# A change to a kernel

A Trainium2 kernel in raw Bass. Each change is traced through the code before it is run; then its result is given, and at the end why.

## The inputs

The reference program's inputs, by name, type and shape:

~~~text
L0_attn_x: float32 [2, 2048, 256]
L0_attn_ln_g: float32 [256]
L0_attn_ln_b: float32 [256]
L0_attn_W_in: float32 [256, 1024]
L0_attn_conv_w: float32 [512, 1, 4]
L0_attn_conv_b: float32 [512]
L0_attn_W_b: float32 [512, 16]
L0_attn_W_c: float32 [512, 16]
L0_attn_W_delta: float32 [512, 512]
L0_attn_b_delta: float32 [512]
L0_attn_log_A: float32 [512, 16]
L0_attn_Dp: float32 [512]
L0_attn_W_out: float32 [512, 256]
L0_ffn_rW1: float32 [256, 512]
L0_ffn_rb1: float32 [512]
L0_ffn_rW2: float32 [512, 4]
L0_ffn_rb2: float32 [4]
L0_ffn_We1: float32 [4, 256, 1024]
L0_ffn_be1: float32 [4, 1024]
L0_ffn_We2: float32 [4, 1024, 256]
L0_ffn_be2: float32 [4, 256]
L1_attn_Wq: float32 [256, 256]
L1_attn_bq: float32 [256]
L1_attn_Wk: float32 [256, 256]
L1_attn_bk: float32 [256]
L1_attn_Wv: float32 [256, 256]
L1_attn_bv: float32 [256]
L1_attn_Wo: float32 [256, 256]
L1_attn_bo: float32 [256]
L1_attn_Wqs: float32 [3, 16]
L1_attn_bqs: float32 [3]
L1_attn_Wks: float32 [3, 16]
L1_attn_bks: float32 [3]
L1_attn_Wvs: float32 [3, 16]
L1_attn_bvs: float32 [3]
L1_attn_temp: float32 []
L1_ffn_W1: float32 [256, 1024]
L1_ffn_b1: float32 [1024]
L1_ffn_W2: float32 [1024, 256]
L1_ffn_b2: float32 [256]
~~~

## The kernel

This version passes the check below. Parts that the changes do not touch are left out, as marked.

~~~python
from contextlib import ExitStack
import numpy as np
import concourse.bass as bass
from concourse import mybir
F32 = mybir.dt.float32
BF16 = mybir.dt.bfloat16
I32 = mybir.dt.int32
ALU = mybir.AluOpType
ACT = mybir.ActivationFunctionType
AX = mybir.AxisListType
P = 128
B, L, D = 2, 2048, 256
TOK = B * L
CH = 512
NCH = TOK // CH
CB = L // CH
TT = CH // P
KD = D // P
DI = 2 * D
DB = DI // P
NS = 16
TAPS = 4
NE = 4
RB = 2 * D // P
HB = 4 * D // P
# ... lines 26 to 36 left out
def at_least(engine, semaphore, value):
    if not (isinstance(value, int) and value <= 0):
        engine.wait_ge(semaphore, value)
# ... lines 40 to 44 left out
    def step(last, alone=False):
# ... lines 46 to 54 left out
        last = nc.vector.bn_stats(stats[:, i, :], src[:, i, :])
    step(last, alone=True)
    for i in range(n):
        last = nc.vector.bn_aggr(mv[:, i, :], stats[:, i, :])
# ... lines 59 to 68 left out
        last = nc.vector.tensor_scalar(dst[:, i, :], src[:, i, :], mv[:, i, 0:1], r[:, i:i + 1],
                                       ALU.subtract, ALU.mult)
# ... lines 71 to 76 left out
        last = nc.vector.bn_stats(stats[:, i, :], src[:, i, :])
# ... lines 78 to 80 left out
        last = nc.vector.bn_aggr(mv[:, i, :], stats[:, i, :])
    last.then_inc(steps, 1)
def norm_apply(nc, done, src, dst, tmp):
    r, shift = tmp[5], tmp[6]
    for i in range(src.shape[1]):
        last = nc.scalar.activation(dst[:, i, :], src[:, i, :], ACT.Identity, scale=r[:, i:i + 1],
                                    bias=shift[:, i:i + 1])
# ... lines 88 to 124 left out
        self.ident = sb("ident", [P, P])
# ... lines 126 to 161 left out
def negate(nc, dve, sh, src, use, u):
# ... lines 163 to 165 left out
    nc.vector.tensor_scalar(sh.neg[:], src, -1.0, None, ALU.mult).then_inc(s["max_read"], 1)
# ... lines 167 to 172 left out
def stage_values(nc, sh, j, b, hd):
    nc.gpsimd.tensor_copy(sh.vh[:, j, :, 0:HD], sh.v_all[:, bass.ds(b * KT, KT), bass.ds(hd * HD, HD)])\
# ... lines 175 to 178 left out
SLOT_OF_UP = [6, 7, 8, 9, 10, 11, 14, 15]
C_RING = 2
# ... lines 181 to 187 stand in the diff
            return ctx.enter_context(nc.sbuf_tensor(name, shape, dt))
        def sem(name):
            return ctx.enter_context(nc.semaphore(name))
        ident = sh.ident
# ... lines 192 to 194 left out
        w_delta = sb("w_delta", [P, DB, DI])
        w_bc3 = sb("w_bc3", [P, DB, 3 * 2 * NS])
        w_out = sb("w_out", [P, DB, D])
        cols = sb("cols", [P, a["cols"].shape[1]])
# ... lines 199 to 211 left out
        def col(name, i=0):
            k = COL_AT[name] + i
            return cols[:, k:k + 1]
        xn_tok = sb("xn_tok", [P, TT, D])
        xnT = sb("xnT", [P, KD, CH])
        halo = sb("halo", [P, DB, TAPS - 1])
        edge = sb("edge", [P, TAPS - 1, DB, TAPS - 1])
        xb = sh.vals[:, 2 * CH * DB:3 * CH * DB].rearrange("p (b t) -> p b t", b=DB)
        deltas_at = [blocks_of[:, 2 * CH * DB:3 * CH * DB].rearrange("p (b t) -> p b t", b=DB),
                     sh.vals[:, 3 * CH * DB:].rearrange("p (b t) -> p b t", b=DB)]
        soft_own = sb("soft", [P, DB, CH])
        dus_at = [blocks_of[:, 3 * CH * DB:].rearrange("p (b t) -> p b t", b=DB), soft_own]
        gate = sb("gate", [P, DB, CH])
# ... lines 225 to 229 left out
        bc_f = sb("bc_f", [6 * NS, CH])
# ... lines 231 to 254 left out
        def spare_of(c):
            return dus_at[(c + 1) % 2] if c + 2 < chunks else soft_own
# ... lines 257 to 265 left out
        ln_tmp = ln_buffers(sb, "ln")
# ... lines 267 to 275 stand in the diff
        s = {n: sem(n) for n in names}
# ... lines 277 to 281 left out
        order = [("router", i) for i in range(RB)] + [("logits", 0)]
        order += [("up", e, i) for e in range(NE) for i in range(HB)]
        for name, n in (("x2T", 2), ("vT", 2), ("v_tok", 2), ("q", 2), ("k", 2), ("cross", 2)):
            order += [(name, i) for i in range(n)]
        use = {key: i for i, key in enumerate(order)}
# ... lines 287 to 301 left out
            last.then_inc(side_full[place(key)[0]], 1)
# ... lines 303 to 309 stand in the diff
            return FIRST_X[e] if first(c) else 4 + e % 2
        def delta_bank(c, m):
            return FIRST_DELTA[m] if first(c) else 5
        def upto(c):
            return c if not isinstance(c, int) else min(c, chunks)
# ... lines 315 to 317 left out
        def inside(c):
            return not isinstance(c, int) or 0 <= c < chunks
# ... lines 320 to 328 left out
        W_SMALL, W_MAMBA = 16 * len(small_loads), 16 * len(mamba_loads)
        W_MOE = 16 * (len(moe_loads) + len(moe_rows))
        @block.sync
        def _(sp):
# ... lines 333 to 344 left out
            def store_c(c):
                sp.wait_ge(s["bc_copied"], c + 1)
                sp.dma_start(scr["c"][bass.ds(c * NS, NS), :], bc_f[NS:2 * NS, :]).then_inc(s["c_stored"], 16)
            def load_w1(c, e):
                if e >= 2:
                    wait_full(sp, c, ("up", e - 2, HB - 1))
                elif not isinstance(c, int) or c > 0:
                    wait_full(sp, c - 1, ("up", e + 2, HB - 1))
# ... lines 353 to 421 left out
            def first_loads():
                for name, n in (("q", 2), ("k", 2), ("kb", 1)):
                    sp.wait_ge(s[name + "_stored"], 16 * n * CB)
                sp.wait_ge(sh.sems["setup"], 2)
                load_stack(sp, sh, scr, 0, 0)
            def more_loads():
# ... lines 428 to 430 left out
                sp.wait_ge(s["y_added"], chunks * NS)
                sp.wait_ge(s["v_stored"], 16 * CB)
# ... lines 433 to 437 left out
            for t, src in mamba_loads:
                sp.dma_start(t, src).then_inc(s["w_mamba"], 16)
# ... lines 440 to 450 left out
        def _(pe):
            mm = nc.tensor.matmul
            begun, quota = [0], [0]
            def start_head(k):
                first = sh.sems
# ... lines 456 to 458 left out
                if k == TURN_0:
                    pe.wait_ge(first["max_ready"], 1)
                    nc.tensor.transpose(ps[0:KT, START_BANK, 0:P], sh.row_max[:], ident[:]).then_inc(first["max_mm"], 1)
# ... lines 462 to 470 left out
                last.then_inc(first["max_mm"], 1)
# ... lines 472 to 476 left out
            def broadcast(c, n):
# ... lines 478 to 480 left out
                mm(ps[:, 2 + n % 2, :], sel[:, n:n + 1].to_broadcast([6 * NS, P]), bc3_at[c % 2][:], start=True, stop=True)\
                    .then_inc(s["b_mm"], 1)
# ... lines 483 to 488 stand in the diff
                for k in range(KD):
                    for i in range(TT):
                        last = nc.tensor.transpose(ps[:, 4 + k, i * P:(i + 1) * P],
                                                   xn_tok[:, i, k * P:(k + 1) * P], ident[:])
                last.then_inc(s["xn_turned"], 1)
            def project_x(c, blocks):
                if first(c):
                    pe.wait_ge(s["w_x"], 16)
                at_least(pe, s["x1T_ready"], c - 1)
                for e in blocks:
                    if e < 2 or first(c):
                        pe.wait_ge(s["xnT_ready"], c * KD + KD)
                    else:
                        pe.wait_ge(s["conv_steps"], c * CONV_STEPS + CONV_STEPS // 2)
                    for k in range(KD):
                        last = mm(ps[:, x_bank(c, e), :], w_in[:, k, e * P:(e + 1) * P], xnT[:, k, :],
                                  start=k == 0, stop=k == KD - 1)
                    last.then_inc(s["xbr_mm"], 1)
            def project_z(c):
                pe.wait_ge(s["xnT_ready"], c * KD + KD)
                pe.wait_ge(s["abs_ready"], (c + 1) * DB)
                at_least(pe, s["r_ready"], c)
                for e in range(DB):
                    if e >= 2:
                        pe.wait_ge(s["gate_ready"], c * DB + e - 1)
                    for k in range(KD):
# ... lines 515 to 523 stand in the diff
                              start=k == 0, stop=k == DB - 1)
                last.then_inc(s["bc_mm"], 1)
            def project_delta(c, m):
                if m == 0 and not first(c):
                    pe.wait_ge(s["bc_copied"], c + 1)
                elif not first(c):
                    pe.wait_ge(s["abs_ready"], c * DB + m)
                for k in range(DB):
                    last = mm(ps[:, delta_bank(c, m), :], w_delta[:, k, m * P:(m + 1) * P], xb[:, k, :],
                              start=k == 0, stop=k == DB - 1)
                last.then_inc(s["delta_mm"], 1)
            def project_out(c):
                pe.wait_ge(s["g_ready"], c + 1)
# ... lines 537 to 546 left out
                last.then_inc(s["out_mm"], 1)
            def turn_x1(c):
                pe.wait_ge(s["ln1_done"], c + 1)
                pe.wait_ge(s["gate_ready"], upto(c + 2) * DB)
# ... lines 551 to 555 left out
                last.then_inc(s["x1_turned"], 1)
            def router(c):
                pe.wait_ge(s["x1T_ready"], c + 1)
# ... lines 559 to 565 left out
                wait_read(pe, c, ("router", RB - 1))
# ... lines 567 to 572 left out
            def turn_weights(c):
                pe.wait_ge(s["router_steps"], c * 8 + 8)
# ... lines 575 to 578 left out
            def base(c):
                pe.wait_ge(s["cwT_ready"], c + 1)
                pe.wait_ge(s["abs_ready"], upto(c + 3) * DB)
# ... lines 582 to 598 left out
            def down(c, e, pair, parts=(0, 1)):
                at = 2 * e + pair
                if 0 in parts:
                    pe.wait_ge(w2_loaded[e % 2], 16 * (c * 2 + e // 2 + 1))
                    if at == 0:
                        at_least(pe, s["kadd_read"], c * KD)
                        pe.wait_ge(s["conv_steps"], upto(c + 3) * CONV_STEPS)
# ... lines 606 to 666 left out
            def add_keys(c, i):
                pe.wait_ge(s["cross_steps"], c + 1)
                if inside(i + 1):
                    pe.wait_ge(s["conv_steps"], (i + 2) * CONV_STEPS)
                if inside(i):
                    pe.wait_ge(s["gate_ready"], (i + 1) * DB)
                if inside(i - 1):
                    pe.wait_ge(s["x1T_ready"], i)
# ... lines 675 to 678 left out
            def key_bias(c, i):
# ... lines 680 to 683 left out
                mm(ps[0:NH, 4, :], bqs[:], cross_of(c), start=True, stop=True).then_inc(s["kb_mm"], 1)
            def iteration(i):
                f, m, q = i + 1, i - 1, i - 2
                if isinstance(i, int) and i == 1:
                    pe.wait_ge(s["w_moe"], W_MOE)
# ... lines 689 to 694 stand in the diff
                        if inside(i):
                            broadcast(i, 1)
# ... lines 697 to 756 left out
                    if n == 11:
                        next_b(i, n)
# ... lines 759 to 765 stand in the diff
                                pe.wait_ge(s["kadd_read"], (q + 1) * KD)
                            project_bc(f)
# ... lines 768 to 774 stand in the diff
                    if n in (14, 15):
                        if n == 14:
# ... lines 777 to 779 left out
                        if n == 14 and inside(m):
# ... lines 781 to 786 stand in the diff
            pe.wait_ge(s["setup_dve"], 5)
            iterations(pe, iteration)
        @block.scalar
        def _(act):
            fn = nc.scalar.activation
            def decays(c, n, blocks=range(DB)):
                for m in blocks:
# ... lines 794 to 796 left out
                    fn(decay[:, n % 2, m, :], deltas_at[c % 2][:, m, :], ACT.Exp,
                       scale=neg_a[:, n * DB + m:n * DB + m + 1]).then_inc(s["decay_ready"], 1)
            def y_begin(c):
                at_least(act, s["g_ready"], c)
                act.wait_ge(s["xb_ready"], (c + 1) * DB)
                for m in range(DB):
                    fn(y[:, m, :], xb[:, m, :], ACT.Copy, scale=col("d_skip", m)).then_inc(s["y_begun"], 1)
            def gates(c):
                for e in range(DB):
                    act.wait_ge(s["z_mm"], c * DB + e + 1)
                    fn(gate[:, e, :], ps[:, 4 + e % 2, :], ACT.Silu).then_inc(s["gate_ready"], 1)
            def copy_xn(c):
                act.wait_ge(s["xn_turned"], c + 1)
                at_least(act, s["z_mm"], c * DB)
                for k in range(KD):
# ... lines 812 to 818 stand in the diff
                    act.wait_ge(s["xbr_mm"], c * DB + e + 1)
# ... lines 820 to 834 stand in the diff
                    act.wait_ge(s["xb_ready"], (c + 1) * DB)
# ... lines 836 to 839 left out
                src = ps[:, delta_bank(c, m), :]
                fn(deltas_at[c % 2][:, m, :], src, ACT.Identity, bias=col("b_delta", m)).then_inc(s["pre_ready"], 1)
                fn(dus_at[c % 2][:, m, :], src, ACT.Abs, bias=col("b_delta", m)).then_inc(s["abs_ready"], 1)
            def soft_exp(c, i):
                soft = dus_at[c % 2][:, 2 * i:2 * i + 2]
                act.wait_ge(s["abs_ready"], c * DB + 2 * i + 2)
                fn(soft, soft, ACT.Exp, scale=-1.0).then_inc(s["soft_ready"], 1)
            def soft_log(c, i):
                soft = dus_at[c % 2][:, 2 * i:2 * i + 2]
                act.wait_ge(s["soft_ready"], c * 4 + 2 * i + 1)
                fn(soft, soft, ACT.Ln, bias=1.0).then_inc(s["soft_ready"], 1)
# ... lines 851 to 863 left out
            def copy_cw(c):
                act.wait_ge(s["cw_turned"], c + 1)
                at_least(act, s["base_mm"], 2 * c)
                fn(cwT[:].rearrange("e s p -> e (s p)"), ps[0:NE, 4, :], ACT.Copy).then_inc(s["cwT_ready"], 1)
            def copy_x1(c):
                act.wait_ge(s["x1_turned"], c + 1)
                fn(x1T[:], ps[:, 4:6, :], ACT.Copy).then_inc(s["x1T_ready"], 1)
# ... lines 871 to 876 left out
            def logit_exps(c):
                act.wait_ge(s["router_steps"], c * 8 + 2)
                fn(lexp[:], lg[:], ACT.Exp).then_inc(s["lexp_ready"], 1)
# ... lines 880 to 900 left out
            def copy_qk(c, name, m):
                j, dst = (0, q_f) if name == "q" else (1, k_f)
                if name == "q" and m == 0:
                    act.wait_ge(s["bc_steps"], 5 * (c + 3 if not isinstance(c, int) else min(c + 3, chunks)))
# ... lines 905 to 908 left out
            def copy_cross(c):
                act.wait_ge(s["delta_ready"], 2 * (c + 3) if not isinstance(c, int) else 2 * min(c + 3, chunks))
# ... lines 911 to 915 left out
            def scale_bias(c):
                act.wait_ge(s["kb_mm"], c + 1)
                act.wait_ge(s["cross_steps"], c + 1)
                fn(bias_of(c), ps[0:NH, 4, :], ACT.Copy, scale=temp[0:NH, :]).then_inc(s["kb_scaled"], 1)
            def iteration(i):
# ... lines 921 to 923 left out
                for n in range(NS):
# ... lines 925 to 944 left out
                    if n == 3:
# ... lines 946 to 956 left out
                            copy_x1(m)
# ... lines 958 to 988 stand in the diff
                        for j in range(2 * NE):
# ... lines 990 to 995 left out
                    if n == 8 and inside(q):
# ... lines 997 to 1003 stand in the diff
            norm0(0)
# ... lines 1005 to 1007 left out
        def _(dve):
# ... lines 1009 to 1015 left out
            def start_head(k):
                first = sh.sems
# ... lines 1018 to 1022 left out
                if k == PAIR * KT:
                    dve.wait_ge(first["max_ready"], 1)
                dve.wait_ge(first["max_mm"], k + 1)
                v.tensor_reduce(sh.tile_max[:, row, half:half + 1],
                                ps[:, START_BANK:START_BANK + PAIR, :].rearrange("p a n -> p (a n)"),
                                AX.X, ALU.max).then_inc(first["max_read"], 1)
                if k == PAIR * KT - 1:
                    row_maxima(nc, dve, sh, PAIR * KT)
# ... lines 1031 to 1036 stand in the diff
                    for j in range(2):
                        e = 2 * pair + j
                        if tap == 0:
                            dve.wait_ge(s["tap_ready"], c * DB + e + 1)
                        else:
                            dve.wait_ge(s["conv_steps"], c * CONV_STEPS + pair * 2 * (TAPS - 1) + 2 * (tap - 1) + j + 1)
                        v.scalar_tensor_tensor(xb[:, e, back:], ps[:, x_bank(c, e), 0:CH - back], col("conv_w", tap * DB + e),
                                               xb[:, e, back:], ALU.mult, ALU.add).then_inc(s["conv_steps"], 1)
            def split_bc(c):
                dve.wait_ge(s["bc_copied"], c + 1)
# ... lines 1047 to 1049 left out
                v.tensor_copy(bc3[:], bc_f[:]).then_inc(steps, 1)
                dve.wait_ge(steps, c * 5 + 1)
                v.tensor_tensor(bc_rest, bc_f[:], bc3[:], ALU.subtract).then_inc(steps, 1)
# ... lines 1053 to 1056 left out
                v.tensor_tensor(bc3[4 * NS:, :], bc_rest[4 * NS:, :], bc_mid[4 * NS:, :],
                                ALU.subtract).then_inc(steps, 1)
# ... lines 1059 to 1066 stand in the diff
            def b_times(c, n, m):
                if n == 0:
# ... lines 1069 to 1071 left out
                at_least(dve, s["h_ready"], (c * NS + n) * DB + m)
                v.tensor_tensor(ps[:, 0, :], dus_at[c % 2][:, m, :], ps[:, 2 + n % 2, :], ALU.mult).then_inc(s["bx_ready"], 1)
# ... lines 1074 to 1079 stand in the diff
                dve.wait_ge(s["bx_ready"], DB * (c * NS + n) + m + 1)
                v.tensor_tensor_scan(h[:, n % 2, m, :], decay[:, n % 2, m, :], ps[:, 0, :],
                                     state[:, n, m:m + 1], ALU.mult, ALU.add).then_inc(s["h_ready"], 1)
            def keep_state(c, n):
                dve.wait_ge(s["h_ready"], (c * NS + n + 1) * DB)
                v.tensor_reduce(state[:, n, :], h[:, n % 2, :, CH - 1:CH].to_broadcast([P, DB, 2]), AX.X, ALU.max)\
                    .then_inc(s["state_kept"], 1)
            def clear_state(c):
                dve.wait_ge(s["h_ready"], c * NS * DB)
                v.memset(state[:], 0.0).then_inc(s["state_cleared"], 1)
# ... lines 1090 to 1096 stand in the diff
                dve.wait_ge(s["residual_loaded"], 16 * (c + 1))
                v.scalar_tensor_tensor(x1_tok[:], residual, 2.0,
                                       ps[:, 4:6, :].rearrange("p a (s n) -> p (a s) n", n=D),
                                       ALU.mult, ALU.add).then_inc(s["r_ready"], 1)
                dve.wait_ge(s["r_ready"], c + 1)
                norm_stats(nc, dve, s["ln1_steps"], c, x1_tok[:], ln_tmp, s["passed_dve"])
            def logits(c):
                steps = s["router_steps"]
# ... lines 1105 to 1112 left out
            def weigh(c):
                steps = s["router_steps"]
                dve.wait_ge(s["lexp_ready"], c + 1)
                v.tensor_reduce(lmax[:], lexp[:], AX.X, ALU.add).then_inc(steps, 1)
# ... lines 1117 to 1119 left out
                v.tensor_tensor(prob[:], lexp[:], lmax[:].unsqueeze(2).to_broadcast([P, TT, NE]),
                                ALU.mult).then_inc(steps, 1)
# ... lines 1122 to 1135 left out
            def base(c):
                dve.wait_ge(s["down_read"], c * 2 * NE + 6)
                for j in (1, 0):
                    dve.wait_ge(s["base_mm"], 2 * c + 2 - j)
                    rows = x1_tok[:, 2 * j:2 * j + 2, :].rearrange("p s n -> p (s n)")
                    v.tensor_tensor(rows, ps[:, 4 + j, :], rows, ALU.add).then_inc(s["base_read"], 1)
            def down(c, e, pair):
                at = 2 * e + pair
                dve.wait_ge(s["down_mm"], c * 2 * NE + at + 1)
                if e == 0:
                    dve.wait_ge(s["x1_turned"], c + 1)
                    dve.wait_ge(s["router_steps"], c * 8 + 8)
# ... lines 1148 to 1160 left out
            def crossed(c):
                for i in range(2):
                    wait_read(dve, c, ("cross", i))
                v.tensor_tensor(cross_of(c), cross_of(c), xc, ALU.mult).then_inc(s["cross_steps"], 1)
# ... lines 1165 to 1184 left out
            def iteration(i):
                f, m, q = i + 1, i - 1, i - 2
                if isinstance(i, int) and i == 1:
                    dve.wait_ge(s["w_moe"], W_MOE)
                    v.tensor_scalar(wqs[CX_AT:, :], wqs[CX_AT:, :], -1.0, None, ALU.mult).then_inc(s["signs_set"], 1)
                    v.tensor_scalar(bqs[CX_AT:, :], bqs[CX_AT:, :], -1.0, None, ALU.mult).then_inc(s["signs_set"], 1)
                for n in range(NS):
                    if n == 0 and inside(i) and i > 0 and i % CB == 0:
                        clear_state(i)
                    if inside(i):
                        for blk in range(2):
                            b_times(i, n, blk)
                            scan(i, n, blk)
                    if n == 12 and inside(i + 2):
                        norm0_stats(i + 2)
                    if n == 5 and inside(q):
# ... lines 1201 to 1207 stand in the diff
                    if n == 14 and inside(f):
                        deltas(f, 0)
# ... lines 1210 to 1215 left out
                    if inside(i):
                        for blk in range(2, DB):
# ... lines 1218 to 1231 left out
                        keys(q)
                    if n == 0 and isinstance(i, int) and i == chunks:
# ... lines 1234 to 1243 stand in the diff
                        down(m, 2, 1)
                    if n == 14 and inside(f):
                        deltas(f, 1)
                    for _ in range(START.get((i, n), 0) if isinstance(i, int) else 0):
                        start_head(begun[0])
# ... lines 1249 to 1255 stand in the diff
            v.memset(powers[:, 1], -0.5).then_inc(s["powers_set"], 1)
            v.memset(powers[:, 2], -1.0).then_inc(s["powers_set"], 1)
# ... lines 1258 to 1262 left out
            v.tensor_scalar(neg_a[:], neg_a[:], -1.0, None, ALU.mult).then_inc(s["setup_dve"], 1)
# ... lines 1264 to 1266 left out
        def _(pool):
            def times_c(c, n):
                pool.wait_ge(c_loaded[n % C_RING], 16 * (c * (NS // C_RING) + n // C_RING + 1))
                pool.wait_ge(s["h_ready"], (c * NS + n + 1) * DB)
                if (c + 1) % CB:
                    pool.wait_ge(s["state_kept"], (c - c // CB) * NS + n + 1)
                for m in range(DB):
                    last = nc.gpsimd.tensor_tensor(h[:, n % 2, m, :], h[:, n % 2, m, :],
                                                   c_sb[:, n % C_RING, :], ALU.mult)
                last.then_inc(s["hc_ready"], 1)
            def add_y(c, n):
                pool.wait_ge(s["hc_ready"], c * NS + n + 1)
                if n == 0:
# ... lines 1280 to 1286 stand in the diff
                pool.wait_ge(s["g_ready"], chunks)
# ... lines 1288 to 1290 left out
                pool.wait_ge(sh.sems["v_loaded"], 16)
# ... lines 1292 to 1302 stand in the diff
                                            cols[:, k:k + DB].unsqueeze(2).to_broadcast([P, DB, TAPS - 1 - tap]),
                                            ALU.mult).then_inc(steps, 1)
                for tap in range(1, TAPS - 1):
                    pool.wait_ge(steps, at + TAPS + tap - 2)
# ... lines 1307 to 1320 stand in the diff
                steps, at = s["parts_steps"], c * 8 + 4 * i
# ... lines 1322 to 1339 left out
            def scale(name, c):
# ... lines 1341 to 1343 left out
                nc.gpsimd.tensor_tensor(ve, mv[:, :, 1], powers[:, 0], ALU.add).then_inc(scaled, 1)
                nc.gpsimd.tensor_tensor(half, mv[:, :, 0], powers[:, 2], ALU.mult).then_inc(scaled, 1)
# ... lines 1346 to 1348 left out
                nc.gpsimd.tensor_tensor(shift, half, r, ALU.mult).then_inc(scaled, 1)
            def iteration(i):
                f, m, q = i + 1, i - 1, i - 2
                for n in range(NS):
# ... lines 1353 to 1358 left out
                    if n == 12 and inside(i + 2):
# ... lines 1360 to 1368 stand in the diff
                    if 4 <= n < 8 and inside(q):
# ... lines 1370 to 1376 left out
def earlier(i):
    if i < 0:
        return i
    back = 1
# ... lines 1381 to 1383 left out
def attention_ffn(nc, a, scr, out, sh, heads=HEADS, chunks=NCH):
    with ExitStack() as ctx:
# ... lines 1386 to 1389 left out
        ident = sh.ident
# ... lines 1391 to 1412 left out
        ps = ctx.enter_context(nc.psum_tensor("ps2", [P, 8, CH], F32))
# ... lines 1414 to 1459 left out
        def _(pe):
            mm = nc.tensor.matmul
# ... lines 1462 to 1478 left out
            def turn_max(u):
                pe.wait_ge(s["max_ready"], u + 1)
                nc.tensor.transpose(ps[0:KT, next_slot(), 0:P], row_max[:], ident[:]).then_inc(s["max_mm"], 1)
# ... lines 1482 to 1590 left out
        def _(act):
            fn = nc.scalar.activation
# ... lines 1593 to 1601 left out
            def copy_values(u):
                act.wait_ge(s["av_mm"], (u + 1) * KT)
                fn(av[:], ps[:, AV_BANK, :], ACT.Copy).then_inc(s["av_copied"], 1)
            def copy_o(c):
                act.wait_ge(s["o_turned"], c + 1)
                fn(oT[:], ps[:, 4:6, :], ACT.Copy).then_inc(s["oT_ready"], 1)
            def copy_x3(c):
                act.wait_ge(s["x3_turned"], c + 1)
                at_least(act, s["up_mm"], c * HB)
                fn(x3T[:], ps[:, 4:6, :], ACT.Copy).then_inc(s["x3T_ready"], 1)
            def hidden(c):
                at_least(act, s["down_mm"], c)
                for i in range(HB):
                    act.wait_ge(s["up_mm"], c * HB + i + 1)
# ... lines 1616 to 1636 left out
        def _(dve):
# ... lines 1638 to 1669 left out
            def stage_o(c, chunk):
                at_least(dve, s["o_turned"], c)
                v.tensor_copy(o_tok[:], o_all[:, bass.ds(chunk * TT, TT), :]).then_inc(s["o_staged"], 1)
            def norm3(c):
# ... lines 1674 to 1677 left out
                v.tensor_tensor(x3[:], ps[:, 4:6, :].rearrange("p a (s n) -> p (a s) n", n=D),
                                x3b[:], ALU.add).then_inc(s["r_ready"], 1)
                dve.wait_ge(s["r_ready"], c + 1)
# ... lines 1681 to 1716 left out
        def _(pool):
# ... lines 1718 to 1726 left out
            with pool.Fori(0, chunks // 2) as r:
                for j in range(2):
                    c = 2 * r + j
                    pool.wait_ge(x2_loaded[j], 16 * (r + 1))
                    nc.gpsimd.tensor_tensor(x3b[:], xr[:, j], bo[:].unsqueeze(1).to_broadcast([P, TT, D]),
                                            ALU.add).then_inc(s["bias_added"], 1)
                    pool.wait_ge(s["ln3_steps"], (c + 1) * LN_STEPS)
# ... lines 1734 to 1741 stand in the diff
    _n += _width
N_COLS = _n
def lay_out(i):
    def blocks(w):
        return np.ascontiguousarray(w.reshape(-1, P, w.shape[1]).transpose(1, 0, 2))
    def column(b):
        return b.reshape(-1, P).T
# ... lines 1749 to 1763 stand in the diff
    bc = np.concatenate([i["L0_attn_W_b"], i["L0_attn_W_c"]] * 3, axis=1)
    a["w_bc3"], a["w_out"] = blocks(bc), blocks(i["L0_attn_W_out"])
    a["r_w1"], a["r_w2"] = blocks(i["L0_ffn_rW1"]), blocks(i["L0_ffn_rW2"])
    a["r_b2"] = i["L0_ffn_rb2"].reshape(1, NE)
    a["e_w1"] = np.stack([blocks(w) for w in i["L0_ffn_We1"]], axis=1)
    a["e_w2"] = np.stack([blocks(w) for w in i["L0_ffn_We2"]], axis=1)
    a["e_b2"] = i["L0_ffn_be2"]
    a["wqkv"] = np.stack([blocks(i["L1_attn_W" + n].T) for n in "qkv"], axis=1)
    wx = np.zeros((2, D, CX2), np.float32)
    xcols = np.zeros((2, CX2), np.float32)
# ... lines 1774 to 1817 left out
~~~

## The check

Each version is built for the chip and then run in the instruction-level simulator with its race detector on. The run must end, and the outputs must be finite and agree with the reference within bounds. A version can fail by a data race, a semaphore race, a deadlock, NaN or inf, wrong values, a read of memory that it has not written, or a refusal by the build. The simulator fills memory that was never written with NaN and refuses most reads of bytes that still belong to an earlier tile.

## Change 1, to the kernel above

~~~diff
--- before.py
+++ after.py
@@ -181,7 +181,9 @@
 DECAYS_LAST = (7, 9)
 SIDE = [6, 7, 1]
 FIRST_X = [4, 5, 6, 7]
-FIRST_DELTA = [0, 1, 6, 7]
+FIRST_DELTA = [0, 1, 2, 3]
+FIRST_BC = 4
+FIRST_Y = [1, 6, 7]
 def mamba_moe_qkv(nc, a, scr, sh, chunks=NCH):
     with ExitStack() as ctx:
         def sb(name, shape, dt=F32):
@@ -267,9 +269,9 @@
         powers = sb("powers", [P, 3, TT])
         ps = ctx.enter_context(nc.psum_tensor("ps1", [P, 8, CH], F32))
         names = """w_small w_x w_mamba w_moe setup_dve x_loaded residual_loaded ln0_steps xn_turned xnT_ready xbr_mm
-            tap_ready conv_steps halo_set edge_steps edge_added xb_ready z_mm gate_ready delta_mm bc_mm bc_copied pre_ready abs_ready
+            tap_ready conv_steps edge_steps edge_added xb_ready z_mm gate_ready delta_mm bc_mm bc_copied pre_ready relu_ready abs_ready
             soft_ready delta_ready du_ready bc_steps b_mm c_stored decay_ready bx_ready h_ready state_kept
-            hc_ready state_cleared y_begun y_added g_ready out_mm r_ready ln1_steps x1_turned x1T_ready router_steps lexp_ready
+            hc_ready state_cleared y_summed y_begun y_added g_ready out_mm r_ready ln1_steps x1_turned x1T_ready router_steps lexp_ready
             down_mm down_read ln2_steps k_steps cross_steps kadd_mm kadd_read kb_mm kb_scaled kb_steps
             parts_steps x2_stored v_stored
             q_stored k_stored kb_stored neg_ready powers_set ln0_scaled ln1_scaled ln2_scaled ln0_done ln1_done ln2_done cw_turned cwT_ready base_mm base_read signs_set passed_sp passed_pe passed_dve passed_pool""".split()
@@ -303,7 +305,9 @@
         def read(last, key):
             last.then_inc(side_free[place(key)[0]], 1)
         CONV_STEPS = (TAPS - 1) * DB
-        EDGE_STEPS = TAPS + 2
+        EDGE_STEPS = TAPS + 1
+        def edges(c):
+            return c - (c + CB - 1) // CB
         def first(c):
             return isinstance(c, int) and c == 0
         def x_bank(c, e):
@@ -483,6 +487,16 @@
             def next_b(i, n):
                 if inside(i):
                     broadcast(i, n + 1)
+            def sum_y(n):
+                pe.wait_ge(s["hc_ready"], n + 1)
+                if n == 0:
+                    pe.wait_ge(s["y_begun"], DB)
+                    pe.wait_ge(s["abs_ready"], DB)
+                    for m, at in enumerate(FIRST_Y):
+                        mm(ps[:, at, :], ident[:], y[:, m, :], start=True, stop=False)
+                for m, at in enumerate(FIRST_Y):
+                    last = mm(ps[:, at, :], ident[:], h[:, n % 2, m, :], start=False, stop=n == NS - 1)
+                last.then_inc(s["y_summed"], 1)
             def turn_xn(c):
                 pe.wait_ge(s["ln0_done"], c + 1)
                 at_least(pe, s["gate_ready"], c * DB)
@@ -515,9 +529,18 @@
                         last = mm(ps[:, 4 + e % 2, :], w_in[:, k, DI + e * P:DI + (e + 1) * P], xnT[:, k, :],
                                   start=k == 0, stop=k == KD - 1)
                     last.then_inc(s["z_mm"], 1)
+            def project_first():
+                pe.wait_ge(s["w_mamba"], W_MAMBA)
+                for k in range(DB):
+                    pe.wait_ge(s["xb_ready"], k + 1)
+                    for m in range(DB):
+                        last = mm(ps[:, delta_bank(0, m), :], w_delta[:, k, m * P:(m + 1) * P], xb[:, k, :],
+                                  start=k == 0, stop=k == DB - 1)
+                        if k == DB - 1:
+                            last.then_inc(s["delta_mm"], 1)
+                    last = mm(ps[0:6 * NS, FIRST_BC, :], w_bc3[:, k, :], xb[:, k, :], start=k == 0, stop=k == DB - 1)
+                last.then_inc(s["bc_mm"], 1)
             def project_bc(c):
-                if first(c):
-                    pe.wait_ge(s["w_mamba"], W_MAMBA)
                 for k in range(DB):
                     pe.wait_ge(s["xb_ready"], c * DB + k + 1)
                     last = mm(ps[0:6 * NS, 5, :], w_bc3[:, k, :], xb[:, k, :],
@@ -689,6 +712,8 @@
                     pe.wait_ge(s["signs_set"], 2)
                 for n in range(NS):
                     quota[0] = START.get((i, n), 0)
+                    if i == 1 and n == 0:
+                        sum_y(NS - 1)
                     if n == 0:
                         if inside(q):
                             down(q, NE - 1, 0)
@@ -759,7 +784,9 @@
                         if inside(m):
                             turn_weights(m)
                             up(m, 2, 1)
-                        if inside(f):
+                        if first(f):
+                            project_first()
+                        elif inside(f):
                             if inside(m):
                                 pe.wait_ge(s["down_read"], m * 2 * NE + 4)
                             if inside(q):
@@ -768,7 +795,7 @@
                     if n in (12, 13):
                         next_b(i, n)
                         for part in range(2):
-                            if inside(f):
+                            if inside(f) and not first(f):
                                 project_delta(f, 2 * (n - 12) + part)
                             if inside(m):
                                 down(m, 2, n - 12, (part,))
@@ -781,6 +808,8 @@
                             base(m)
                     if n == 15 and inside(f):
                         broadcast(f, 0)
+                    if i == 0 and n > 0:
+                        sum_y(n - 1)
                     while quota[0] > 0:
                         spare()
             pe.wait_ge(s["w_small"], W_SMALL)
@@ -812,7 +841,7 @@
                     fn(xnT[:, k, :], ps[:, 4 + k, :], ACT.Identity, scale=col("ln_g", k), bias=col("ln_b", k))\
                         .then_inc(s["xnT_ready"], 1)
             def copy_x(c, blocks):
-                act.wait_ge(s["edge_steps"], (c + 1) * EDGE_STEPS)
+                at_least(act, s["edge_steps"], edges(c + 1) * EDGE_STEPS)
                 at_least(act, s["y_begun"], c * DB)
                 at_least(act, s["du_ready"], c * 2)
                 for e in blocks:
@@ -820,15 +849,41 @@
                     fn(halo[:, e, :], ps[:, x_bank(c, e), CH - TAPS + 1:], ACT.Copy)
                     fn(xb[:, e, :], ps[:, x_bank(c, e), :], ACT.Identity, scale=col("conv_w", (TAPS - 1) * DB + e),
                        bias=col("conv_b", e)).then_inc(s["tap_ready"], 1)
+            def first_blocks():
+                def silu(e):
+                    act.wait_ge(s["conv_steps"], (e + 1) * (TAPS - 1))
+                    fn(xb[:, e, :], xb[:, e, :], ACT.Silu).then_inc(s["xb_ready"], 1)
+                copy_x(0, (0, 1))
+                silu(0)
+                copy_x(0, (2,))
+                silu(1)
+                copy_x(0, (3,))
+                silu(2)
+                silu(3)
+            def first_soft():
+                for m in range(DB):
+                    act.wait_ge(s["delta_mm"], m + 1)
+                    fn(dus_at[0][:, m, :], ps[:, delta_bank(0, m), :], ACT.Abs, bias=col("b_delta", m))\
+                        .then_inc(s["abs_ready"], 1)
+                copy_bc(0)
+                for i in range(2):
+                    soft_exp(0, i)
+                for i in range(2):
+                    soft = dus_at[0][:, 2 * i:2 * i + 2]
+                    act.wait_ge(s["soft_ready"], i + 1)
+                    fn(soft, soft, ACT.Ln, bias=1.0).then_inc(s["soft_ready"], 1)
             def silus(c):
-                act.wait_ge(s["edge_added"], c + 1)
+                if c % CB:
+                    act.wait_ge(s["edge_added"], edges(c + 1))
+                else:
+                    act.wait_ge(s["conv_steps"], (c + 1) * CONV_STEPS)
                 for e in range(DB):
                     fn(xb[:, e, :], xb[:, e, :], ACT.Silu).then_inc(s["xb_ready"], 1)
             def copy_bc(c):
                 act.wait_ge(s["bc_mm"], c + 1)
                 at_least(act, s["c_stored"], 16 * c)
                 at_least(act, s["bc_steps"], 5 * c)
-                fn(bc_f[:], ps[0:6 * NS, 5, :], ACT.Copy).then_inc(s["bc_copied"], 1)
+                fn(bc_f[:], ps[0:6 * NS, FIRST_BC if first(c) else 5, :], ACT.Copy).then_inc(s["bc_copied"], 1)
             def copy_delta(c, m):
                 act.wait_ge(s["delta_mm"], c * DB + m + 1)
                 if m == 0:
@@ -958,31 +1013,35 @@
                         if inside(i):
                             decays(i, 4, (2, 3))
                     if n == 4:
-                        if inside(f):
+                        if first(f):
+                            first_blocks()
+                        elif inside(f):
                             copy_x(f, (0, 1))
                         if inside(q):
                             copy_cross(q)
                     if n == 5:
                         if inside(m):
                             routers(m)
-                        if inside(f):
+                        if inside(f) and not first(f):
                             copy_x(f, (2, 3))
-                    if n == 8 and inside(f):
+                    if n == 8 and inside(f) and not first(f):
                         silus(f)
-                    if n == 12 and inside(f):
+                    if n == 12 and first(f):
+                        first_soft()
+                    if n == 12 and inside(f) and not first(f):
                         copy_delta(f, 0)
                         copy_delta(f, 1)
-                    if n == 13 and inside(f):
+                    if n == 13 and inside(f) and not first(f):
                         copy_delta(f, 2)
                         soft_exp(f, 0)
                         soft_log(f, 0)
                     if n == 13 and inside(i + 2) and not first(f):
                         norm0(i + 2)
-                    if n == 13 and inside(f):
+                    if n == 13 and inside(f) and not first(f):
                         copy_delta(f, 3)
                     if n == 1 and first(i):
                         norm0(1)
-                    if n == 14 and inside(f):
+                    if n == 14 and inside(f) and not first(f):
                         soft_exp(f, 1)
                         soft_log(f, 1)
                     if inside(m):
@@ -997,7 +1056,7 @@
                         scale_bias(q)
                     if n == 11 and inside(m):
                         copy_cw(m)
-                    if n == 11 and inside(f):
+                    if n == 11 and inside(f) and not first(f):
                         copy_bc(f)
             act.wait_ge(s["w_small"], W_SMALL)
             fn(neg_a[:], neg_a[:], ACT.Exp).then_inc(s["neg_ready"], 1)
@@ -1031,6 +1090,20 @@
             def norm0_stats(c):
                 dve.wait_ge(s["x_loaded"], 16 * (c + 1))
                 norm_stats(nc, dve, s["ln0_steps"], c, xn_tok[:], ln_tmp, s["passed_dve"])
+            def conv_first():
+                for e in range(DB):
+                    dve.wait_ge(s["tap_ready"], e + 1)
+                    for tap in range(TAPS - 1):
+                        back = TAPS - 1 - tap
+                        if tap > 0:
+                            dve.wait_ge(s["conv_steps"], e * (TAPS - 1) + tap)
+                        v.scalar_tensor_tensor(xb[:, e, back:], ps[:, x_bank(0, e), 0:CH - back],
+                                               col("conv_w", tap * DB + e), xb[:, e, back:], ALU.mult, ALU.add)\
+                            .then_inc(s["conv_steps"], 1)
+            def relu_first(m):
+                dve.wait_ge(s["abs_ready"], m + 1)
+                v.tensor_scalar(deltas_at[0][:, m, :], ps[:, delta_bank(0, m), :], col("b_delta", m), 0.0,
+                                ALU.add, ALU.max).then_inc(s["relu_ready"], 1)
             def conv(c, pair):
                 for tap in range(TAPS - 1):
                     back = TAPS - 1 - tap
@@ -1059,8 +1132,11 @@
             def deltas(c, i):
                 half = slice(2 * i, 2 * i + 2)
                 delta, soft = deltas_at[c % 2][:, half], dus_at[c % 2][:, half]
-                dve.wait_ge(s["pre_ready"], c * DB + 2 * i + 2)
-                dve.wait_ge(s["soft_ready"], c * 4 + 2 * i + 2)
+                if first(c):
+                    dve.wait_ge(s["relu_ready"], 2 * i + 2)
+                else:
+                    dve.wait_ge(s["pre_ready"], (c - 1) * DB + 2 * i + 2)
+                dve.wait_ge(s["soft_ready"], 3 + i if first(c) else c * 4 + 2 * i + 2)
                 v.scalar_tensor_tensor(delta, delta, 0.0, soft, ALU.max, ALU.add).then_inc(s["delta_ready"], 1)
                 dve.wait_ge(s["delta_ready"], c * 2 + i + 1)
                 v.tensor_tensor(soft, delta, xb[:, half], ALU.mult).then_inc(s["du_ready"], 1)
@@ -1074,6 +1150,8 @@
             def scan(c, n, m):
                 if m == 0:
                     at_least(dve, s["y_added"], c * NS + n - 1)
+                    if c * NS + n - 1 <= NS:
+                        at_least(dve, s["y_summed"], c * NS + n - 1)
                 if n == 0 and m == 0 and c > 0 and c % CB == 0:
                     dve.wait_ge(s["state_cleared"], c // CB)
                 dve.wait_ge(s["decay_ready"], (c * NS + n) * DB + m + 1)
@@ -1090,7 +1168,14 @@
             def gated(c):
                 dve.wait_ge(s["y_added"], (c + 1) * NS)
                 dve.wait_ge(s["gate_ready"], (c + 1) * DB)
-                v.tensor_tensor(g[:], y[:], gate[:], ALU.mult).then_inc(s["g_ready"], 1)
+                if c > 0:
+                    v.tensor_tensor(g[:], y[:], gate[:], ALU.mult).then_inc(s["g_ready"], 1)
+                    return
+                dve.wait_ge(s["y_summed"], NS)
+                for m, at in enumerate(FIRST_Y):
+                    v.tensor_tensor(g[:, m, :], ps[:, at, :], gate[:, m, :], ALU.mult)
+                last = DB - 1
+                v.tensor_tensor(g[:, last, :], y[:, last, :], gate[:, last, :], ALU.mult).then_inc(s["g_ready"], 1)
             def norm1_stats(c):
                 at_least(dve, s["ln2_done"], c)
                 dve.wait_ge(s["out_mm"], c + 1)
@@ -1201,7 +1286,7 @@
                         crossed(q)
                     if n == 6 and inside(m):
                         logits(m)
-                    if n == 6 and inside(f):
+                    if n == 6 and inside(f) and not first(f):
                         conv(f, 1)
                     if n == 7 and i == chunks:
                         keys(q)
@@ -1234,10 +1319,15 @@
                         set_stacks((0,))
                     if n == 3 and isinstance(i, int) and i == chunks:
                         set_stacks(range(1, ROT))
-                    if n == 4 and inside(f):
+                    if n == 4 and first(f):
+                        conv_first()
+                    elif n == 4 and inside(f):
                         conv(f, 0)
                     if n == 9 and inside(q):
                         split_bias(q)
+                    if n == 12 and first(f):
+                        for blk in range(DB):
+                            relu_first(blk)
                     if n == 12 and inside(f):
                         split_bc(f)
                     if n == 14 and inside(m):
@@ -1249,7 +1339,6 @@
                         begun[0] += 1
                     if n == 7 and inside(m):
                         weigh(m)
-            v.memset(halo[:], 0.0).then_inc(s["halo_set"], 1)
             v.memset(state[:], 0.0).then_inc(s["setup_dve"], 1)
             v.memset(beats[:], 0.0).then_inc(s["setup_dve"], 1)
             v.memset(powers[:, 0], EPS).then_inc(s["powers_set"], 1)
@@ -1280,7 +1369,7 @@
                     pool.wait_ge(s["y_begun"], (c + 1) * DB)
                 else:
                     pool.wait_ge(s["y_added"], c * NS + n)
-                for m in range(DB):
+                for m in range(DB) if c > 0 else range(len(FIRST_Y), DB):
                     last = nc.gpsimd.tensor_tensor(y[:, m, :], y[:, m, :], h[:, n % 2, m, :], ALU.add)
                 last.then_inc(s["y_added"], 1)
             def first_values():
@@ -1292,11 +1381,8 @@
                 for j in range(ROT):
                     stage_values(nc, sh, j, 0, j)
             def mix_edge(c):
-                steps, at = s["edge_steps"], c * EDGE_STEPS
-                if isinstance(c, int) and c == 0:
-                    pool.wait_ge(s["halo_set"], 1)
-                else:
-                    pool.wait_ge(s["tap_ready"], c * DB)
+                steps, at = s["edge_steps"], edges(c) * EDGE_STEPS
+                pool.wait_ge(s["tap_ready"], c * DB)
                 for tap in range(TAPS - 1):
                     k = COL_AT["conv_w"] + tap * DB
                     nc.gpsimd.tensor_tensor(edge[:, tap, :, 0:TAPS - 1 - tap], halo[:, :, tap:],
@@ -1307,14 +1393,9 @@
                     there = edge[:, 0, :, 0:TAPS - 1 - tap]
                     nc.gpsimd.tensor_tensor(there, there, edge[:, tap, :, 0:TAPS - 1 - tap], ALU.add)\
                         .then_inc(steps, 1)
-                pool.wait_ge(steps, at + EDGE_STEPS - 1)
-                keep = cols[:, bass.ds(COL_AT["keep"] + c, 1)]
-                nc.gpsimd.tensor_tensor(edge[:, 0], edge[:, 0],
-                                        keep.unsqueeze(2).to_broadcast([P, DB, TAPS - 1]), ALU.mult)\
-                    .then_inc(steps, 1)
             def add_edge(c):
                 pool.wait_ge(s["conv_steps"], (c + 1) * CONV_STEPS)
-                pool.wait_ge(s["edge_steps"], (c + 1) * EDGE_STEPS)
+                pool.wait_ge(s["edge_steps"], edges(c + 1) * EDGE_STEPS)
                 nc.gpsimd.tensor_tensor(xb[:, :, 0:TAPS - 1], xb[:, :, 0:TAPS - 1], edge[:, 0], ALU.add)\
                     .then_inc(s["edge_added"], 1)
             def split(c, i, src, part):
@@ -1360,9 +1441,9 @@
                         scale("ln0", i + 2)
                     if inside(i):
                         add_y(i, n)
-                    if n == 1 and inside(f):
+                    if n == 1 and inside(f) and f % CB:
                         mix_edge(f)
-                    if n == 6 and inside(f):
+                    if n == 6 and inside(f) and f % CB:
                         add_edge(f)
                     if n == 8 and isinstance(i, int) and i == chunks:
                         first_values()
@@ -1734,8 +1815,7 @@
                     nc.gpsimd.tensor_tensor(y[:, j], x3[:], b2[:].unsqueeze(1).to_broadcast([P, TT, D]),
                                             ALU.add).then_inc(s["x3b_ready"], 1)
 COL_ORDER = [("ln_g", KD), ("ln_b", KD), ("conv_w", TAPS * DB), ("conv_b", DB), ("b_delta", DB),
-             ("d_skip", DB), ("r_b1", RB), ("e_b1", NE * HB), ("bq", KD), ("bk", KD), ("bv", KD),
-             ("keep", NCH + 1)]
+             ("d_skip", DB), ("r_b1", RB), ("e_b1", NE * HB), ("bq", KD), ("bk", KD), ("bv", KD)]
 COL_AT, _n = {}, 0
 for _name, _width in COL_ORDER:
     COL_AT[_name] = _n
@@ -1749,15 +1829,13 @@
     a = {"x": i["L0_attn_x"].reshape(TOK, D)}
     a["ident"] = np.eye(P, dtype=np.float32)
     a["part_rows"] = np.tile(np.eye(2 * NS, dtype=np.float32), (3, 1))
-    keep = np.ones((P, NCH + 1), np.float32)
-    keep[:, ::NCH // B] = 0.0
     conv_w = i["L0_attn_conv_w"][:, 0, :]
     cols = {"ln_g": column(i["L0_attn_ln_g"]), "ln_b": column(i["L0_attn_ln_b"]),
             "conv_w": conv_w.reshape(DB, P, TAPS).transpose(1, 2, 0).reshape(P, -1),
             "conv_b": column(i["L0_attn_conv_b"]), "b_delta": column(i["L0_attn_b_delta"]),
             "d_skip": column(i["L0_attn_Dp"]), "r_b1": column(i["L0_ffn_rb1"]),
             "e_b1": column(i["L0_ffn_be1"].reshape(-1)), "bq": column(i["L1_attn_bq"]),
-            "bk": column(i["L1_attn_bk"]), "bv": column(i["L1_attn_bv"]), "keep": keep}
+            "bk": column(i["L1_attn_bk"]), "bv": column(i["L1_attn_bv"])}
     a["cols"] = np.concatenate([cols[n] for n, _ in COL_ORDER], axis=1)
     a["log_a"] = i["L0_attn_log_A"].reshape(DB, P, NS).transpose(1, 2, 0).reshape(P, -1)
     a["w_in"], a["w_delta"] = blocks(i["L0_attn_W_in"]), blocks(i["L0_attn_W_delta"])
~~~

### Trace

1. Hunks in order.
- Constants: `FIRST_DELTA` becomes banks 0 to 3; `FIRST_BC` is 4; `FIRST_Y` is banks 1, 6, 7.
- Names: `halo_set` goes; `relu_ready` and `y_summed` come.
- `EDGE_STEPS` drops from 6 to 5; `edges(c)` counts the chunks that get an edge.
- PE: `sum_y` adds y and h into banks 1, 6, 7; `project_first` replaces the chunk 0 `project_bc` and `project_delta`.
- ACT: `first_blocks` and `first_soft`; `silus` and `copy_bc` are adjusted.
- DVE: `conv_first`, `relu_first`; new waits in `deltas` and `scan`; a split `gated`; the halo memset goes.
- Pool: chunk 0 `add_y` handles block 3 only; `mix_edge` and `add_edge` are skipped at `f % CB == 0`.
- Columns: `keep` is removed.

2. Edge counts. CB is 2048/512 = 4. `edges(0)`=0, `edges(1)`=1-1=0, `edges(2)`=1, `edges(4)`=3, `edges(5)`=5-2=3, `edges(8)`=6. `mix_edge` increments three times for the products and twice for the sums, which is 5. Its inner waits `at + TAPS + tap - 2` are at+3 and at+4. `copy_x(4)` waits for 15, the end of `mix_edge(3)`, so halo is free. `mix_edge(5)` waits for `tap_ready` 20, so it reads chunk 4's halo. At chunk 4 `silus` waits for `conv_steps` 60 instead of `edge_added`; chunk 5 waits for `edge_added` edges(6)=4, from chunks 1, 2, 3, 5. The counts agree.

3. Is halo or `keep` still read unwritten? Chunk 0 no longer calls `mix_edge`. The first reader is `mix_edge(1)`, behind `tap_ready` 4, with ACT's halo copies ahead of those increments on a FIFO engine. A boundary chunk starts from zero history, so omitting its edge is what multiplying by keep=0 gave.

4. `first_blocks` against `conv_first`. ACT taps blocks 0 and 1, then silu(0) waits for `conv_steps` 3. DVE does block 0 after `tap_ready` 1, with waits 1 and 2 inside, and reaches 3. ACT then taps block 2 (tap_ready 3), silu(1) waits for 6, and so on to 12. DVE never needs a tap behind a silu that needs that same conv. Chunk 0's projections need only `xnT_ready`, so no cycle appears. DVE reads bank 4+e only after ACT has finished it.

5. `project_first`. At k=0, after `xb_ready` 1, it writes banks 0 to 3 and bank 4. Bank 4 held x block 0. Silu(0) followed all three conv reads of it, and ACT's own reads preceded `tap_ready`. Five groups are open in five banks, so no start flag clears another group's bits; the Trainium skill's PSUM page makes that clearing per bank and quadrant. `delta_mm` reaches 4 and `bc_mm` reaches 1, as later chunks expect.

6. Abs, relu and exp. ACT Abs of bank m waits for `delta_mm` m+1; relu of bank m waits for `abs_ready` m+1, so ACT and DVE do not meet in one bank. The PSUM input, pointer scalar and immediate are ordinary VectorE operands. `soft_ready` runs exp, exp, ln, ln: 1, 2, 3, 4; `deltas(0, i)` waits for 3+i. For c=1 it waits for 4+2i+2, which is right. `pre_ready` starts with chunk 1, hence `(c - 1) * DB`. The sum max(x,0)+ln(1+exp(-|x|)) is unchanged.

7. Does `broadcast(0, 0)` overwrite bank 2 before delta block 2 is read? Its first waits are in lines left out, but its operand bc3 comes from `split_bc(0)`. That stands after the four relus on DVE and waits for `bc_copied`, which ACT raises after its four Abs. A wait for the finished bc3 therefore covers both readers of banks 2 and 3.

8. Does `project_z(0)` overwrite bank 4 before `copy_bc(0)` reads it? The printed wait `abs_ready` 4 is now insufficient, since `copy_bc(0)` follows the Abs operations. The call is left out. However, its `r_ready` c wait needs chunk c-1's output, formed in iteration c, which places the call there. `broadcast(f, 0)` at iteration -1, n=15 precedes it on PE and carries the `bc_copied` to split chain. The overwrite is ordered.

9. `sum_y` start. Sum 0 waits for `hc_ready` 1, `y_begun` 4 and `abs_ready` 4. Bank 1 held delta block 1: ACT's read is covered by `abs_ready`, and DVE's by relu to delta to decay to scan to h to Pool. Banks 6 and 7 held x blocks 2 and 3, read before their silus. y and h are written, and `ident` is FP32 like both.

10. h reuse. Slot n%2 is read by Pool and PE. `scan(0, 2)` waits for `y_summed` 1; `scan(0, 15)` for 14; `scan(1, 0)` for 15; `scan(1, 1)` for 16, admitted by `<= NS`. Later, 16 has been met for good. `hc_ready` sits on Pool's last product; each core runs in order and completion needs all eight, so it covers blocks 0 to 2.

11. Can PE's new waits deadlock? At iteration 0, slot n ends with `sum_y(n-1)`, needing scan n-1, which needs `y_summed` n-2 from slot n-1. The broadcast for n-1 is already issued. Middle trip: slot 12 waits for delta copies on ACT, whose neighbouring decays need scans 11 or 12, needing sums issued by slots 10 or 11. Last: `sum_y(15)` opens iteration 1 and needs scan 15, with `y_summed` 14 from slot 14. `gated(0)` comes later on DVE and holds nothing this needs. No loop closes in the printed lines.

12. Results and bank release. Pool adds block 3 only and still raises `y_added` by one. `gated(0)` waits for `y_added` 16 and `y_summed` 16, reads banks 1, 6, 7, multiplies by gate, and raises `g_ready` on its last FIFO instruction. `y_begin(1)` waits for `g_ready` 1, so y is not overwritten early. The next users of banks 6, 7, 1 are the side groups, beginning with `router(0)`. That waits for `x1T_ready` 1, which follows turn, norm and output projection of g. During iteration 0, chunk 1 uses 4 and 5 for x, bc and delta; broadcasts use 2 and 3; b times uses 0.

13. Weighing. No fault was found. The riskiest new access is the chunk 0 use of bank 4 for B/C, since `abs_ready` no longer covers its reader; the `broadcast(f, 0)` before iteration 0 closes it, given its hidden wait for bc3. Next is h reuse, closed by `at_least(dve, s["y_summed"], c * NS + n - 1)`. The forecast is a pass, with residual doubt in omitted waits.

Verdict before the run: it passes the check (chance of passing: 83 in 100).

### Result

The version passed the check.

## Why change 1 passed

A near version failed with a data race:

~~~text
PsumBankConflict: PSUM bank conflict (core 0): Activation READ(ps1) and the earlier DVE READ(ps1) both use PSUM bank 0, partitions 0-31, and nothing orders them: the earlier instruction is DVE instruction #36 and engine Activation is only synchronized with DVE instructions through #27.
[cut]
~~~

From that version to this one:

~~~diff
--- before.py
+++ after.py
@@ -1102,5 +1102,5 @@
                             .then_inc(s["conv_steps"], 1)
             def relu_first(m):
-                dve.wait_ge(s["delta_mm"], m + 1)
+                dve.wait_ge(s["abs_ready"], m + 1)
                 v.tensor_scalar(deltas_at[0][:, m, :], ps[:, delta_bank(0, m), :], col("b_delta", m), 0.0,
                                 ALU.add, ALU.max).then_inc(s["relu_ready"], 1)
~~~

The change gives the chunk 0 delta banks a second reader. In the kernel before it, the printed `copy_delta` made both results on ScalarE. Now `first_soft` does the Abs on ScalarE, and `relu_first` reads the same `ps[:, delta_bank(0, m), :]` on VectorE.

Both need `delta_mm` m+1, so that wait orders each behind the matmul but not one behind the other. The line that separates them is `dve.wait_ge(s["abs_ready"], m + 1)`. The Abs itself increments `abs_ready`, so relu m starts only after the ScalarE read of bank m is complete. ScalarE may meanwhile read bank m+1, which is a different bank.

The near version differs only there: it waits for `delta_mm`. Its message names two reads of `ps1`, by Activation and DVE, in bank 0, "and nothing orders them". `FIRST_DELTA` puts block 0 in bank 0, so the pair is likely the first Abs and `relu_first(0)`; the message gives DVE instruction #36 without its source line.

The deciding rule is in the message, and the Trainium skill's PSUM page agrees: two engines on one bank and quadrant at once collide, ScalarE read with VectorE read included. By that page the near version could also return wrong data on a chip (not run). The pass does not settle chip behaviour.

The trace in hindsight. The forecast was right. Step 6 decided it: it set the Abs wait against the relu wait and closed the very pair the near version breaks. Step 13 named bank 4 as riskiest, though the near version failed in bank 0.

Step 11 is false where it says scan n-1 "needs `y_summed` n-2 from slot n-1". `sum_y(n - 1)` in slot n brings the count to n, so count n-2 comes from slot n-2. The same step's later numbers, slots 10, 11 and 14, are right, and its conclusion stands. Step 4 is also false where it says that chunk 0's projections "need only `xnT_ready`": the printed `project_x` also waits for `w_x` 16 on the first chunk. That wait is the same before and after the change, and the pass bears out the step's conclusion that no cycle appears.

Steps 7 and 8 rested on left-out lines: the wait for bc3 inside `broadcast` and the place of the `project_z` call. Step 9's FP32 claim also rested on declarations not printed. The pass settles these doubts for the simulator's check only.

To carry over. When a change lets VectorE read a PSUM bank and quadrant that ScalarE also reads, check that one read is ordered behind the other, as here by a wait on a semaphore the other reader increments, or by a chain of waits that leads back to it; a shared wait on the matmul alone leaves the two reads unordered.
